# A change to a kernel

A Trainium2 kernel in raw Bass. Each change is traced through the code before it is run; then its result is given, and at the end why.

## The inputs

From the reference program:

~~~python
kernel_name = 'mk_conv_seq_d2_conv_nchw128_03a95c'
~~~

The reference program's inputs, by name, type and shape:

~~~text
x: float32 [32, 128, 64, 64]
L0_conv_od_weight: float32 [4, 128, 1, 3, 3]
L0_conv_fc_w: float32 [16, 128]
L0_conv_bn_gamma: float32 [16]
L0_conv_bn_beta: float32 [16]
L0_conv_bn_mean: float32 [16]
L0_conv_bn_var: float32 [16]
L0_conv_ch_w: float32 [128, 16]
L0_conv_ch_b: float32 [128]
L0_conv_sp_w: float32 [9, 16]
L0_conv_sp_b: float32 [9]
L0_conv_ke_w: float32 [4, 16]
L0_conv_ke_b: float32 [4]
L0_conv_b1_w: float32 [128, 128]
L0_conv_b1_b: float32 [128]
L0_conv_b2_w: float32 [128, 128]
L0_conv_b2_b: float32 [128]
L0_conv_ln_w: float32 [128]
L0_conv_ln_b: float32 [128]
L1_conv_W_in: float32 [128, 512]
L1_conv_conv_w: float32 [256, 2]
L1_conv_conv_b: float32 [256]
L1_conv_W_x: float32 [256, 40]
L1_conv_W_dt: float32 [8, 256]
L1_conv_b_dt: float32 [256]
L1_conv_A_log: float32 [256, 16]
L1_conv_D: float32 [256]
L1_conv_W_out: float32 [256, 128]
L1_conv_gn_gamma: float32 [128]
L1_conv_gn_beta: float32 [128]
~~~

## The kernel

This version passes the check below. Parts that the changes do not touch are left out, as marked.

~~~python
from contextlib import ExitStack
import concourse.bass as bass
import concourse.mybir as mybir
import numpy as np
F32 = mybir.dt.float32
BF16 = mybir.dt.bfloat16
ALU = mybir.AluOpType
ACT = mybir.ActivationFunctionType
AX = mybir.AxisListType
LN_EXP = "natural_log_exp_and_others"
P = 128
H = W = 64
L = H * W
T = 512
CH = L // T
ROWS = T // W
DI = 2
NS = 16
DSUB = P // NS
SUB = 2 * P // DSUB
SLOTS = SUB // 2
QUADS = SUB // 4
R = 8
NDBL = R + 2 * NS
KK = 4
AA = 16
TAPS = 9
HQ = 4
RD = 4
RX = 3
BN_EPS, LN_EPS, GN_EPS = 1e-5, 1e-6, 1e-5
GROUPS = 4
NJ = 4
NQ = NS // NJ
DG = 4
DW = P // DG
QUADS = DI * NQ
NT = QUADS * DG
RA = 3
HQ = 4
DK = 2
PE_XH, PE_DBL, PE_DT, PE_OUT, PE_Z = (3, 4), 8, 10, 15, 17
PE_CONV = (5, 6, 7, 9, 11, 12, 13, 14, 16)
PE_Y, PE_GC, PE_VAR = 21, 26, 28
ACT_XH, ACT_DBL, ACT_SP, ACT_OUT, ACT_Z = 5, 9, (11, 12, 13), 16, 18
ACT_CONV, ACT_GELU, ACT_SQ, ACT_RSTD = 20, 22, 27, 29
DVE_NORM, DVE_Y1, DVE_DT, DVE_Y0, DVE_GATE = 1, 9, 14, 23, 25
POOL_DTX = 4
GN_STATS, GN_SUM, GN_MOM, GN_RSTD, GN_SCALE, GN_SILU, GN_ADD = 18, 22, 23, 24, 26, 29, (30, 31)
def subgroup(i):
    u = i // 2
    return u // 8, 2 * (u % 2) + i % 2, (u % 8) // 2
def bank_age(i):
    return RA if i >= RA else next(NT + i - j for j in range(NT - 1, 0, -1) if j % RA == i % RA)
def build_program(nc, a, out):
    B = a["x"].shape[0]
    x_d = a["x"].rearrange("b c h w -> b c (h w)")
    o_d = out.rearrange("b c h w -> b c (h w)")
    dt_d = nc.dram_tensor("dt_d", [2, DI, P, T], F32, kind="Internal").ap()
    dtx_d = nc.dram_tensor("dtx_d", [2, DI, P, T], F32, kind="Internal").ap()
    bc_d = nc.dram_tensor("bc_d", [2, 2 * NS, T], F32, kind="Internal").ap()
    ctx = ExitStack()
    with ctx:
        def sb(name, shape, dt=F32):
            return ctx.enter_context(nc.sbuf_tensor(name, shape, dt))
        def sem(name):
            return ctx.enter_context(nc.semaphore(name))
# ... lines 68 to 71 left out
        Wz = sb("Wz", [P, 2 * P])
# ... lines 73 to 83 left out
        osum = sb("osum", [P, 2, CH])
# ... lines 85 to 87 left out
        gbuf = sb("gbuf", [P, T])
        sq = sb("sq", [P, T])
        ysb = sq
        xh = sb("xh", [P, 2, DI, T])
        sz = sb("sz", [P, 2, DI, T])
# ... lines 93 to 95 left out
        dtx = sp
        dt_rep = sb("dt_rep", [P, DI, DG, T])
        dtx_rep = sb("dtx_rep", [P, DI, DG, T])
        bc_rep = sb("bc_rep", [P, 2, 2, NQ, T])
        dbx = sb("dbx", [P, 2, DG, T])
        hq = sb("hq", [P, HQ, DG, T])
        carry = sb("carry", [P, QUADS, DG])
        y = sb("y", [P, DI, T])
# ... lines 104 to 112 left out
        ps_a = ctx.enter_context(nc.psum_tensor("ps_a", [P, RA, T], F32))
        ps_b = ctx.enter_context(nc.psum_tensor("ps_b", [P, T], F32))
        ps_acc = ctx.enter_context(nc.psum_tensor("ps_acc", [P, T], F32))
        pp = ctx.enter_context(nc.psum_tensor("pp", [P, 3, T], F32))
        def x1_cols(c, shift=0):
            c = c % CH
            return (x1n if c < 2 else x1)[:, 1 - shift + c * T:1 - shift + (c + 1) * T]
# ... lines 120 to 145 left out
        bc_repd = [sem("bc_repd_even"), sem("bc_repd_odd")]
        n_weights = len(names) + 1 + DI * DG * NJ
        block = ctx.enter_context(nc.Block())
        mm = nc.tensor.matmul
        @block.sync
        def _(sp_e):
# ... lines 152 to 160 left out
            def load_image(b, k):
                sp_e.dma_start(xp[k], x_d[bass.ds(b, 1)].rearrange("o c l -> (o c) l")).then_inc(xpool_loaded[k], 16)
# ... lines 163 to 169 left out
            def load_x(b, c):
                if not (isinstance(b, int) and b * CH + c < 2):
                    sp_e.wait_ge(x1_done, b * CH + c - 1)
                    sp_e.sem_inc(wait_taken, 1)
                r0, r1 = max(ROWS * (c % CH) - 1, 0), min(ROWS * (c % CH + 1) + 1, H)
                d0 = r0 - (ROWS * (c % CH) - 1)
                sp_e.dma_start(xin[:, c % 2, d0 * W:(d0 + r1 - r0) * W],
                               x_d[bass.ds(b + c // CH, 1), :, r0 * W:r1 * W].rearrange("o c l -> (o c) l")
                               ).then_inc(x_loaded[c % 2], 16)
            def spread_bc(b, c):
# ... lines 180 to 183 left out
                if not first:
                    sp_e.wait_ge(cmul_done, (b * CH + c - 1) * QUADS)
                    sp_e.sem_inc(wait_taken, 1)
                sp_e.wait_ge(bc_out, 16 * (b * CH + c + 1))
                sp_e.sem_inc(wait_taken, 1)
                rows = bc_d[c % 2].rearrange("(k m j) t -> k j m t", k=2, m=NQ)
                for k in range(2):
                    for j in range(NJ):
                        sp_e.dma_start(bc_rep[DW * j:DW * j + DW, c % 2, k, :, :],
                                       rows[k, j].unsqueeze(0).to_broadcast([DW, NQ, T])).then_inc(bc_repd[c % 2], 16)
            def spread_dt(b, c, d):
                if d == 0:
                    sp_e.wait_ge(dt_done, b * CH + c + 1)
                    sp_e.sem_inc(wait_taken, 1)
                    sp_e.dma_start(dt_d[c % 2].rearrange("d p t -> p d t"), dt[:]).then_inc(dt_out, 16)
                    sp_e.wait_ge(dt_out, 16 * (b * CH + c + 1))
                    sp_e.sem_inc(wait_taken, 1)
                if not (isinstance(b, int) and b * CH + c == 0):
                    sp_e.wait_ge(exp_done, (b * CH + c - 1) * NT + DG * NQ * (d + 1))
                    sp_e.sem_inc(wait_taken, 1)
                src = dt_d[c % 2, d].rearrange("(g w) t -> w g t", g=DG)
                for j in range(NJ):
                    sp_e.dma_start(dt_rep[DW * j:DW * j + DW, d, :, :], src).then_inc(dt_repd[d], 16)
            def spread_dtx(b, c, d):
                if d == 0:
# ... lines 209 to 211 left out
                    sp_e.wait_ge(dtx_out, 16 * (b * CH + c + 1))
                    sp_e.sem_inc(wait_taken, 1)
                if not (isinstance(b, int) and b * CH + c == 0):
                    sp_e.wait_ge(bmul_dve, (b * CH + c - 1) * QUADS + NQ * (d + 1))
                    sp_e.sem_inc(wait_taken, 1)
                    sp_e.wait_ge(bmul_pool, (b * CH + c - 1) * QUADS + NQ * (d + 1))
                    sp_e.sem_inc(wait_taken, 1)
                src = dtx_d[c % 2, d].rearrange("(g w) t -> w g t", g=DG)
                for j in range(NJ):
                    sp_e.dma_start(dtx_rep[DW * j:DW * j + DW, d, :, :], src).then_inc(dtx_repd[d], 16)
            def store(b):
                for k in range(4):
                    sp_e.wait_ge(fin_done, b * 4 + k + 1)
                    sp_e.sem_inc(wait_taken, 1)
                    sp_e.dma_start(o_d[bass.ds(b, 1), :, k * (L // 4):(k + 1) * (L // 4)].rearrange("o c l -> (o c) l"),
                                   o[:, k * (L // 4):(k + 1) * (L // 4)]).then_inc(stored, 16)
            def chunk(b, c, end):
                if c + 2 < end:
                    load_x(b, c + 2)
                if c + 1 < end:
                    spread_bc(b, c + 1)
                    spread_dt(b, c + 1, 0)
                    spread_dtx(b, c + 1, 0)
                    spread_dt(b, c + 1, 1)
                    spread_dtx(b, c + 1, 1)
                if c == CH:
                    store(b)
# ... lines 239 to 255 left out
        def _(pe):
# ... lines 257 to 266 left out
            def conv(b, c, t0, t1):
                taps = [4, 0, 1, 2, 3, 5, 6, 7, 8]
                rows = xin[:, c % 2, :].rearrange("p (r w) -> p r w", w=W)
                acc = pp[:, 2, :].rearrange("p (r w) -> p r w", w=W)
                for n in range(t0, t1):
                    kh, kw = divmod(taps[n], 3)
                    ra, rb = (1 if c % CH == 0 and kh == 0 else 0), (ROWS - 1 if c % CH == CH - 1 and kh == 2 else ROWS)
                    ca, cb = (1 if kw == 0 else 0), (W - 1 if kw == 2 else W)
                    last = mm(acc[:, ra:rb, ca:cb], diag[:, taps[n], :], rows[:, ra + kh:rb + kh, ca + kw - 1:cb + kw - 1],
                              start=(n == 0), stop=(n == TAPS - 1))
                if t1 == TAPS:
                    last.then_inc(conv_done, 1)
            def step_conv(b, c, t0, t1):
                if t0 == 0:
                    pe.wait_ge(x_loaded[c % 2], 16 * (b * (CH // 2) + c // 2 + 1))
                    if c % CH == 0:
                        pe.wait_ge(diag_ready, b + c // CH + 1)
                    if not (isinstance(b, int) and b * CH + c == 0):
                        pe.wait_ge(t2_done, b * CH + c)
                conv(b, c, t0, t1)
            def step_y(b, c):
                pe.wait_ge(y_evac, b * CH + c + 1)
                if not (isinstance(b, int) and b * CH + c == 0):
                    pe.wait_ge(z_done, b * CH + c)
                mm(pp[:, 2, :], w["b1T"][:], ysb[:], start=True, stop=True)
                mm(pp[:, 0, :], w["b2T"][:], ysb[:], start=True, stop=True).then_inc(y12_done, 1)
            def step_gc(b, c):
                pe.wait_ge(g_done, b * CH + c + 1)
                mm(pp[:, 2, :], w["center"][:], gbuf[:], start=True, stop=True).then_inc(gc_done, 1)
            def step_var(b, c):
                pe.wait_ge(sq_done, b * CH + c + 1)
                mm(pp[:, 0, :], w["ones"][:], sq[:], start=True, stop=True).then_inc(var_done, 1)
            def step_xh(b, c, d):
                if d == 0:
                    pe.wait_ge(x1_done, b * CH + c + 1)
                mm(pp[:, d, :], W_taps[:, 1, d * P:(d + 1) * P], x1_cols(c), start=True, stop=False)
                mm(pp[:, d, :], W_taps[:, 0, d * P:(d + 1) * P], x1_cols(c, shift=1), start=False,
                   stop=True).then_inc(xh_mm, 1)
            def step_dbl(b, c):
                pe.wait_ge(xh_done, 2 * (b * CH + c + 1))
                for d in range(DI):
                    last = mm(pp[0:NDBL, 0, :], w["Wx"][:, d, :], xh[:, c % 2, d, :], start=(d == 0), stop=(d == 1))
                last.then_inc(dbl_mm, 1)
            def step_dt(b, c):
                pe.wait_ge(dbl_done, b * CH + c + 1)
                for d in range(DI):
                    last = mm(pp[:, d, :], w["wdt"][:, d * P:(d + 1) * P], dbl[0:NDBL + 1, c % 2, :], start=True, stop=True)
                last.then_inc(dt_mm, 1)
            def step_z(b, c):
                for d in (1, 0):
                    if d == 1:
                        pe.wait_ge(dt_done, b * CH + c + 1)
                    elif not (isinstance(b, int) and b * CH + c < 2):
                        pe.wait_ge(o_done, b * CH + c - 1)
                    last = mm(pp[:, d, :], Wz[:, d * P:(d + 1) * P], x1_cols(c), start=True, stop=True)
                last.then_inc(z_mm, 1)
            def step_out(b, c, alone=False):
                pe.wait_ge(yz_done, 2 * (b * CH + c + 1))
                if not alone:
                    pe.wait_ge(dt_done, b * CH + c + 3)
                for d in range(DI):
                    last = mm(pp[:, 0, :], w["Wout"][:, d, :], y[:, d, :], start=(d == 0), stop=(d == 1))
                last.then_inc(out_mm, 1)
            def group_sums(b):
                pe.wait_ge(gst_done, b + 1)
                mm(pp[:, 1, 0:2], w["gblock"][:], gst[:], start=True, stop=True).then_inc(gmm_done, 1)
            def select_b(b, c, q):
                n = (b * CH + c) * QUADS + q
                pe.wait_ge(dbl_done, b * CH + c + 1)
                if not (isinstance(n, int) and n == 0):
                    pe.wait_ge(bmul_dve, n)
                mm(ps_b[:], bsel[:, q % NQ, :], dbl[0:NDBL + 1, c % 2, :], start=True, stop=True).then_inc(bsel_mm, 1)
            def sum_states(b, c, q):
                n = (b * CH + c) * QUADS + q
                if q % NQ == 0:
                    d = q // NQ
                    if not (isinstance(n, int) and n == 0):
                        pe.wait_ge(yz_done, (b * CH + c) * DI + d)
                    pe.wait_ge(xh_done, 2 * (b * CH + c + 1))
                    mm(ps_acc[:], D_diag[:, d, :], xh[:, c % 2, d, :], start=True, stop=False, skip_group_check=True)
                pe.wait_ge(cmul_done, n + 1)
                for g in range(DG):
                    last = mm(ps_acc[DW * g:DW * g + DW, :], dsum[:], hq[:, q % HQ, g, :], start=False,
                              stop=(q % NQ == NQ - 1), skip_group_check=True)
                last.then_inc(sum_done, 1)
            def chunk(b, c, end):
                for u in range(NT):
                    s, g = divmod(u, DG)
                    if g == 0:
                        if s >= 2:
                            sum_states(b, c, s - 2)
                        elif c:
                            sum_states(b, c - 1, s + QUADS - 2)
                    if c and u == PE_OUT:
                        step_out(b, c - 1, alone=c + 1 >= end)
                    if c + 1 < end:
                        for d in range(DI):
                            if u == PE_XH[d]:
                                step_xh(b, c + 1, d)
                        if u == PE_DBL:
                            step_dbl(b, c + 1)
                        if u == PE_DT:
                            step_dt(b, c + 1)
                        if u == PE_Z:
                            step_z(b, c + 1)
                    if c + 2 < end:
                        for k in range(TAPS):
                            if u == PE_CONV[k]:
                                step_conv(b, c + 2, k, k + 1)
                        if u == PE_Y:
                            step_y(b, c + 2)
                        if u == PE_GC:
                            step_gc(b, c + 2)
                        if u == PE_VAR:
                            step_var(b, c + 2)
                    if c == CH and u == GN_SUM:
                        pe.wait_ge(z_done, b * CH + CH + 2)
                        group_sums(b)
                    if g == 3:
                        if s + 2 < QUADS:
                            select_b(b, c, s + 2)
                        elif c + 1 < end:
                            select_b(b, c + 1, s + 2 - QUADS)
            step_conv(0, 0, 0, TAPS)
            step_y(0, 0)
            step_gc(0, 0)
            step_var(0, 0)
            step_xh(0, 0, 0)
            step_xh(0, 0, 1)
            step_dbl(0, 0)
            step_dt(0, 0)
            step_z(0, 0)
            step_conv(0, 1, 0, TAPS)
            step_y(0, 1)
            step_gc(0, 1)
            step_var(0, 1)
            select_b(0, 0, 0)
            select_b(0, 0, 1)
            chunk(0, 0, CH + 3)
            with pe.Fori(0, B - 1, 1) as b:
                for c in range(1, CH + 1):
# ... lines 408 to 411 left out
            sum_states(B - 1, CH - 1, QUADS - 1)
            pe.wait_ge(o_done, B * CH - 1)
            step_out(B - 1, CH - 1, alone=True)
            group_sums(B - 1)
        @block.scalar
        def _(act):
            A = nc.scalar.activation
# ... lines 419 to 433 left out
            def evac_conv(b, c):
                act.wait_ge(conv_done, b * CH + c + 1)
                A(ysb[:], pp[:, 2, :], ACT.Copy).then_inc(y_evac, 1)
            def gelu(b, c):
                act.wait_ge(y12_done, b * CH + c + 1)
                A(gbuf[:], pp[:, 2, :], ACT.Gelu, bias=w["vec0"][:, 0:1]).then_inc(gelu_done, 1)
            def square(b, c):
                act.wait_ge(gc_done, b * CH + c + 1)
                A(sq[:], pp[:, 2, :], ACT.Square).then_inc(sq_done, 1)
            def rstd(b, c):
                act.wait_ge(var_done, b * CH + c + 1)
                A(sq[:], pp[:, 0, :], ACT.Ln, bias=eps[:, 1:2]).then_inc(lnv_done, 1)
                act.wait_ge(lnv_done, b * CH + c + 1)
                A(sq[:], sq[:], ACT.Exp, scale=-0.5).then_inc(rstd_done, 1)
            def silu_xh(b, c, d):
                act.wait_ge(xh_mm, 2 * (b * CH + c) + d + 1)
                A(xh[:, c % 2, d, :], pp[:, d, :], ACT.Silu, bias=w["cb"][:, d:d + 1]).then_inc(xh_done, 1)
            def evac_dbl(b, c):
                act.wait_ge(dbl_mm, b * CH + c + 1)
                if not (isinstance(b, int) and b * CH + c < 2):
                    act.wait_ge(bc_out, 16 * (b * CH + c - 1))
                    act.wait_ge(bsel_mm, (b * CH + c - 1) * QUADS)
                A(dbl[0:NDBL, c % 2, :], pp[0:NDBL, 0, :], ACT.Copy).then_inc(dbl_done, 1)
            def softplus_tail(b, c, k):
                if k == 0:
                    act.wait_ge(dt_mm, b * CH + c + 1)
                    if not (isinstance(b, int) and b * CH + c == 0):
                        act.wait_ge(dtx_out, 16 * (b * CH + c))
                    A(sp[:], pp[:, 0:2, :], ACT.Abs).then_inc(sp_done, 1)
                else:
                    act.wait_ge(sp_done, 3 * (b * CH + c) + k)
                    if k == 1:
                        A(sp[:], sp[:], ACT.Exp, scale=-1.0).then_inc(sp_done, 1)
                    else:
                        A(sp[:], sp[:], ACT.Ln, bias=1.0).then_inc(sp_done, 1)
            def silu_z(b, c):
                act.wait_ge(z_mm, b * CH + c + 1)
                A(sz[:, c % 2, :, :], pp[:, 0:2, :], ACT.Silu).then_inc(z_done, 1)
            def evac_out(b, c):
                act.wait_ge(out_mm, b * CH + c + 1)
                if c == 0:
                    act.wait_ge(stored, 64 * b + 16)
                A(o[:, c * T:(c + 1) * T], pp[:, 0, :], ACT.Identity, accum_out=osum[:, 0, c:c + 1])
                A(y[:, 0, :], pp[:, 0, :], ACT.Square, accum_out=osum[:, 1, c:c + 1]).then_inc(o_done, 1)
            def decay(b, c, i):
                n = (b * CH + c) * NT + i
                q, g = divmod(i, DG)
                if i % (DG * NQ) == 0:
                    act.wait_ge(dt_repd[q // NQ], 16 * NJ * (b * CH + c + 1))
                if not (isinstance(n, int) and n < RA):
                    act.wait_ge(scan_done, n - bank_age(i) + 1)
                A(ps_a[:, i % RA, :], dt_rep[:, q // NQ, g, :], ACT.Exp,
                  scale=A_neg[:, q // NQ, q % NQ, g:g + 1]).then_inc(exp_done, 1)
            def keep_carry(b, c, q):
                n = (b * CH + c) * QUADS + q
                act.wait_ge(scan_done, DG * (n + 1))
                A(carry[:, q, :].unsqueeze(2), hq[:, q % HQ, :, T - 1:T], ACT.Copy).then_inc(carry_done, 1)
            def group_rstd(b):
                act.wait_ge(gmv_done, 3 * b + 3)
                A(gmv[:, 2:3], gmv[:, 2:3], ACT.Ln, bias=eps[:, 2:3]).then_inc(grs_done, 1)
                act.wait_ge(grs_done, 2 * b + 1)
                A(gmv[:, 3:4], gmv[:, 2:3], ACT.Exp, scale=-0.5).then_inc(grs_done, 1)
            def group_silu(b):
                act.wait_ge(gsc_done, 3 * b + 3)
                for k in range(4):
                    piece = o[:, k * (L // 4):(k + 1) * (L // 4)]
                    A(piece, piece, ACT.Silu, scale=gmv[:, 4:5], bias=gmv[:, 5:6]).then_inc(silu_done, 1)
                act.preload_act_table_set(LN_EXP)
            def chunk(b, c, end):
                for u in range(NT):
                    s, g = divmod(u, DG)
                    if g == 0:
                        if s:
                            keep_carry(b, c, s - 1)
                        elif c:
                            keep_carry(b, c - 1, QUADS - 1)
                    if u + RA < NT:
                        decay(b, c, u + RA)
                    elif c + 1 < end:
                        decay(b, c + 1, u + RA - NT)
                    if c and u == ACT_OUT:
                        evac_out(b, c - 1)
                    if c + 1 < end:
                        if u == ACT_XH:
                            silu_xh(b, c + 1, 0)
                            silu_xh(b, c + 1, 1)
                            act.preload_act_table_set(LN_EXP)
                        if u == ACT_DBL:
                            evac_dbl(b, c + 1)
                        for k in range(3):
                            if u == ACT_SP[k]:
                                softplus_tail(b, c + 1, k)
                        if u == ACT_Z:
                            silu_z(b, c + 1)
                            act.preload_act_table_set(LN_EXP)
                    if c + 2 < end:
                        if u == ACT_CONV:
                            evac_conv(b, c + 2)
                        if u == ACT_GELU:
                            gelu(b, c + 2)
                            act.preload_act_table_set(LN_EXP)
                        if u == ACT_SQ:
                            square(b, c + 2)
                        if u == ACT_RSTD:
                            rstd(b, c + 2)
                    if c == CH and u == GN_RSTD:
                        group_rstd(b)
                    if c == CH and u == GN_SILU:
                        group_silu(b)
# ... lines 543 to 552 left out
            evac_dbl(0, 0)
            for k in range(3):
                softplus_tail(0, 0, k)
            silu_z(0, 0)
            evac_conv(0, 1)
            gelu(0, 1)
            act.preload_act_table_set(LN_EXP)
# ... lines 560 to 574 left out
        def _(dve):
# ... lines 576 to 622 left out
            dve.wait_ge(t_done, n)
            v.tensor_tensor(wts[:], wts[:], spke[:, :, 0:9], ALU.mult).then_inc(t_done, 1)
            dve.wait_ge(t_done, n + 1)
            v.tensor_tensor(wts[:], wts[:], kmx.unsqueeze(2).to_broadcast([P, B, TAPS]), ALU.mult).then_inc(t_done, 1)
            setup_t = n + 2
            v.tensor_scalar(A_neg[:], A_neg[:], -1.0, None, ALU.mult)
# ... lines 629 to 633 left out
            def gate(b, c):
                dve.wait_ge(gelu_done, b * CH + c + 1)
                v.scalar_tensor_tensor(gbuf[:], pp[:, 0, :], w["vec0"][:, 1:2], gbuf[:], ALU.add, ALU.mult).then_inc(g_done, 1)
            def norm(b, c):
                dve.wait_ge(rstd_done, b * CH + c + 1)
                v.scalar_tensor_tensor(gbuf[:], pp[:, 2, :], w["vec0"][:, 2:3], sq[:], ALU.mult, ALU.mult).then_inc(t2_done, 1)
            def add_input(b, c):
                dve.wait_ge(t2_done, b * CH + c + 1)
                v.scalar_tensor_tensor(x1_cols(c), gbuf[:], w["vec0"][:, 3:4],
                                       xin[:, c % 2, W:W + T], ALU.add, ALU.add).then_inc(x1_done, 1)
            def softplus(b, c):
                dve.wait_ge(sp_done, 3 * (b * CH + c + 1))
                if not (isinstance(b, int) and b * CH + c == 0):
                    dve.wait_ge(dt_out, 16 * (b * CH + c))
                v.scalar_tensor_tensor(dt[:], pp[:, 0:2, :], 0.0, sp[:], ALU.max, ALU.add).then_inc(dt_done, 1)
            def y_gate(b, c, d):
                dve.wait_ge(sum_done, (b * CH + c) * QUADS + NQ * (d + 1))
                dve.wait_ge(z_done, b * CH + c + 1)
                if d == 0 and not (isinstance(b, int) and b * CH + c == 0):
                    dve.wait_ge(o_done, b * CH + c)
                v.tensor_tensor(y[:, d, :], ps_acc[:], sz[:, c % 2, d, :], ALU.mult).then_inc(yz_done, 1)
            def weigh_inputs(b, c, q):
                n = (b * CH + c) * QUADS + q
                d = q // NQ
                dve.wait_ge(bsel_mm, n + 1)
                if q % NQ == 0:
                    dve.wait_ge(dtx_repd[d], 16 * NJ * (b * CH + c + 1))
                if not (isinstance(n, int) and n < 2):
                    dve.wait_ge(scan_done, DG * (n - 1))
                v.tensor_tensor(dbx[:, q % 2, 0:DK, :], dtx_rep[:, d, 0:DK, :],
                                ps_b[:].unsqueeze(1).to_broadcast([P, DK, T]), ALU.mult).then_inc(bmul_dve, 1)
            def scan(b, c, i):
                q, g = divmod(i, DG)
                m = (b * CH + c) * QUADS + q
                if g == 0:
                    dve.wait_ge(bmul_dve, m + 1)
                    if not (isinstance(m, int) and m < HQ):
                        dve.wait_ge(sum_done, m - HQ + 1)
                    if c % CH:
                        dve.wait_ge(carry_done, m - QUADS + 1)
                if g == DK:
                    dve.wait_ge(bmul_pool, m + 1)
                dve.wait_ge(exp_done, (b * CH + c) * NT + i + 1)
                v.tensor_tensor_scan(hq[:, q % HQ, g, :], ps_a[:, i % RA, :], dbx[:, q % 2, g, :],
                                     carry[:, q, g:g + 1] if c % CH else 0.0, ALU.mult, ALU.add).then_inc(scan_done, 1)
            def make_diag(b):
                v.tensor_tensor(diag[:], w["ident"][:].unsqueeze(1).to_broadcast([P, TAPS, P]),
                                wts[:, bass.ds(b, 1), :].rearrange("p o k -> p (o k)").unsqueeze(2).to_broadcast([P, TAPS, P]),
                                ALU.mult).then_inc(diag_ready, 1)
            def group_stats(b):
                dve.wait_ge(o_done, b * CH + CH)
                v.tensor_reduce(gst[:].unsqueeze(2), osum[:], AX.X, ALU.add).then_inc(gst_done, 1)
            def group_moments(b):
                dve.wait_ge(gmm_done, b + 1)
                v.tensor_copy(gmv[:, 0:2], pp[:, 1, 0:2]).then_inc(gmv_done, 1)
                dve.wait_ge(gmv_done, 3 * b + 1)
                v.scalar_tensor_tensor(gmv[:, 2:3], gmv[:, 0:1], gmv[:, 0:1], gmv[:, 1:2], ALU.mult,
                                       ALU.subtract).then_inc(gmv_done, 1)
                dve.wait_ge(gmv_done, 3 * b + 2)
                v.tensor_scalar(gmv[:, 2:3], gmv[:, 2:3], -1.0, 0.0, ALU.mult, ALU.max).then_inc(gmv_done, 1)
            def group_scale(b):
                dve.wait_ge(grs_done, 2 * b + 2)
                v.tensor_tensor(gmv[:, 4:5], gmv[:, 3:4], w["gn"][:, 0:1], ALU.mult).then_inc(gsc_done, 1)
                dve.wait_ge(gsc_done, 3 * b + 1)
                v.tensor_tensor(gmv[:, 5:6], gmv[:, 0:1], gmv[:, 4:5], ALU.mult).then_inc(gsc_done, 1)
                dve.wait_ge(gsc_done, 3 * b + 2)
                v.tensor_tensor(gmv[:, 5:6], w["gn"][:, 1:2], gmv[:, 5:6], ALU.subtract).then_inc(gsc_done, 1)
            def add_residual(b, k):
                s = slice(k * (L // 4), (k + 1) * (L // 4))
                dve.wait_ge(silu_done, 4 * b + k + 1)
                v.tensor_tensor(o[:, s], o[:, s], x1[:, 1 + s.start:1 + s.stop], ALU.add).then_inc(fin_done, 1)
            def keep_next(done):
                if done is not None:
                    dve.wait_ge(fin_done, done)
                v.tensor_copy(x1[:, 1:1 + 2 * T], x1n[:, 1:1 + 2 * T])
            def chunk(b, c, end):
                for u in range(NT):
                    s, g = divmod(u, DG)
                    scan(b, c, u)
                    if g == 1:
                        if s + 1 < QUADS:
                            weigh_inputs(b, c, s + 1)
                        elif c + 1 < end:
                            weigh_inputs(b, c + 1, 0)
                    if c and u == DVE_Y1:
                        y_gate(b, c - 1, 1)
                    if u == DVE_Y0:
                        y_gate(b, c, 0)
                    if c + 1 < end:
                        if u == DVE_NORM:
                            norm(b, c + 1)
                            add_input(b, c + 1)
                        if u == DVE_DT:
                            softplus(b, c + 1)
                    if c + 2 < end:
                        if u == DVE_GATE:
                            gate(b, c + 2)
                        if c == CH - 2 and u == 0:
                            dve.wait_ge(conv_done, b * CH + CH)
                            make_diag(b + 1)
                    if c == CH:
                        if u == GN_STATS:
                            group_stats(b)
                        if u == GN_MOM:
                            group_moments(b)
                        if u == GN_SCALE:
                            group_scale(b)
                        if u == GN_ADD[0]:
                            add_residual(b, 0)
                            add_residual(b, 1)
                        if u == GN_ADD[1]:
                            add_residual(b, 2)
                            add_residual(b, 3)
                            keep_next(4 * b + 4)
# ... lines 748 to 768 left out
        def _(pool):
            g = nc.gpsimd
            def dt_x(b, c):
                pool.wait_ge(dt_done, b * CH + c + 1)
                pool.wait_ge(xh_done, 2 * (b * CH + c + 1))
                g.tensor_tensor(dtx[:], dt[:], xh[:, c % 2, :, :], ALU.mult).then_inc(dtx_done, 1)
            def weigh_inputs(b, c, q):
                n = (b * CH + c) * QUADS + q
                d = q // NQ
                if q == 0:
                    pool.wait_ge(bc_repd[c % 2], 16 * 2 * NJ * (b * (CH // 2) + c // 2 + 1))
                if q % NQ == 0:
                    pool.wait_ge(dtx_repd[d], 16 * NJ * (b * CH + c + 1))
                if not (isinstance(n, int) and n < 2):
                    pool.wait_ge(scan_done, DG * (n - 1))
                g.tensor_tensor(dbx[:, q % 2, DK:DG, :], dtx_rep[:, d, DK:DG, :],
                                bc_rep[:, c % 2, 0, q % NQ, :].unsqueeze(1).to_broadcast([P, DG - DK, T]),
                                ALU.mult).then_inc(bmul_pool, 1)
            def weigh_states(b, c, q):
                n = (b * CH + c) * QUADS + q
                quad = hq[:, q % HQ, :, :]
                pool.wait_ge(carry_done, n + 1)
                g.tensor_tensor(quad, quad, bc_rep[:, c % 2, 1, q % NQ, :].unsqueeze(1).to_broadcast([P, DG, T]),
                                ALU.mult).then_inc(cmul_done, 1)
            def chunk(b, c, end):
                for s in range(QUADS):
                    if s + 1 < QUADS:
                        weigh_inputs(b, c, s + 1)
                    elif c + 1 < end:
                        weigh_inputs(b, c + 1, 0)
                    if s:
                        weigh_states(b, c, s - 1)
                    elif c:
                        weigh_states(b, c - 1, QUADS - 1)
                    if c + 1 < end and s == POOL_DTX:
                        dt_x(b, c + 1)
            pool.wait_ge(batch_done, 1)
            dt_x(0, 0)
            weigh_inputs(0, 0, 0)
            chunk(0, 0, CH + 3)
            with pool.Fori(0, B - 1, 1) as b:
                for c in range(1, CH + 1):
# ... lines 811 to 858 left out
def kernel(**inputs):
    import concourse.bacc as _bacc
    from concourse.bass_utils import run_bass_kernel_spmd as _run
    arrays = _layout(inputs)
    nc = _bacc.Bacc("TRN2", target_bir_lowering=False, num_devices=1)
    args = {n: nc.dram_tensor(f"in_{n}", v.shape, mybir.dt.from_np(v.dtype), kind="ExternalInput").ap()
            for n, v in arrays.items()}
    out = nc.dram_tensor("out", arrays["x"].shape, F32, kind="ExternalOutput").ap()
    build_program(nc, args, out)
    r = _run(nc, [{f"in_{n}": v for n, v in arrays.items()}], core_ids=[0])
    return r.results[0]["out"]
~~~

## The check

Each version is built for the chip and then run in the instruction-level simulator with its race detector on. The run must end, and the outputs must be finite and agree with the reference within bounds. A version can fail by a data race, a semaphore race, a deadlock, NaN or inf, wrong values, a read of memory that it has not written, or a refusal by the build. The simulator fills memory that was never written with NaN and refuses most reads of bytes that still belong to an earlier tile. The race detector takes semaphore waits and drains, with what follows from them, as order. Queue order serves between TensorE's matmuls and transposes, except in the row-tile case below; on another engine it does not order a compute instruction's write after an earlier compute instruction's read, whatever the distance. It also counts as data races, when nothing orders them, two engines on one PSUM bank and 32-partition quadrant, reads included; two matmuls from different row tiles of one tiling mode into one bank and quadrant; and two Pool instructions in which different Q7 cores both read or both write the same 16 partitions, the cores being counted from each operand's start partition. A wait on an engine's compute instruction covers its earlier compute instructions. Most reads of SBUF or PSUM bytes last written under another tensor's name are refused, padding included.

## Change 1, to the kernel above

~~~diff
--- before.py
+++ after.py
@@ -38,20 +38,22 @@
 NT = QUADS * DG
 RA = 3
 HQ = 4
-DK = 2
-PE_XH, PE_DBL, PE_DT, PE_OUT, PE_Z = (3, 4), 8, 10, 15, 17
-PE_CONV = (5, 6, 7, 9, 11, 12, 13, 14, 16)
-PE_Y, PE_GC, PE_VAR = 21, 26, 28
-ACT_XH, ACT_DBL, ACT_SP, ACT_OUT, ACT_Z = 5, 9, (11, 12, 13), 16, 18
-ACT_CONV, ACT_GELU, ACT_SQ, ACT_RSTD = 20, 22, 27, 29
-DVE_NORM, DVE_Y1, DVE_DT, DVE_Y0, DVE_GATE = 1, 9, 14, 23, 25
+NB = 2
+PE_XH, PE_Z, PE_DBL, PE_DT, PE_OUT = (1, 2), (3, 5), 8, 12, 18
+PE_CONV = (8, 9, 10, 11, 13, 14, 15, 16, 17)
+PE_Y, PE_GC, PE_VAR = 19, 25, 28
+ACT_XZ, ACT_DBL, ACT_SP, ACT_OUT = 5, 10, (13, 14, 15), 23
+ACT_CONV, ACT_GELU, ACT_SQ, ACT_RSTD = 18, 21, 27, 30
+DVE_NORM, DVE_Y1, DVE_DT, DVE_Y0, DVE_GATE = 0, 8, 17, 24, 25
 POOL_DTX = 4
-GN_STATS, GN_SUM, GN_MOM, GN_RSTD, GN_SCALE, GN_SILU, GN_ADD = 18, 22, 23, 24, 26, 29, (30, 31)
+GN_STATS, GN_SUM, GN_MOM, GN_RSTD, GN_SCALE, GN_SILU, GN_ADD = 24, 25, 26, 27, 28, 29, (30, 31)
 def subgroup(i):
     u = i // 2
     return u // 8, 2 * (u % 2) + i % 2, (u % 8) // 2
 def bank_age(i):
     return RA if i >= RA else next(NT + i - j for j in range(NT - 1, 0, -1) if j % RA == i % RA)
+def slot(q):
+    return 1 + q // 2 % 2 if q % 2 else 0
 def build_program(nc, a, out):
     B = a["x"].shape[0]
     x_d = a["x"].rearrange("b c h w -> b c (h w)")
@@ -96,8 +98,9 @@
         dtx = sp
         dt_rep = sb("dt_rep", [P, DI, DG, T])
         dtx_rep = sb("dtx_rep", [P, DI, DG, T])
-        bc_rep = sb("bc_rep", [P, 2, 2, NQ, T])
-        dbx = sb("dbx", [P, 2, DG, T])
+        b_rep = sb("b_rep", [P, 2, NB, T])
+        c_rep = sb("c_rep", [P, 2, NQ, T])
+        dbx = sb("dbx", [P, 3, DG, T])
         hq = sb("hq", [P, HQ, DG, T])
         carry = sb("carry", [P, QUADS, DG])
         y = sb("y", [P, DI, T])
@@ -187,10 +190,12 @@
                 sp_e.wait_ge(bc_out, 16 * (b * CH + c + 1))
                 sp_e.sem_inc(wait_taken, 1)
                 rows = bc_d[c % 2].rearrange("(k m j) t -> k j m t", k=2, m=NQ)
-                for k in range(2):
-                    for j in range(NJ):
-                        sp_e.dma_start(bc_rep[DW * j:DW * j + DW, c % 2, k, :, :],
-                                       rows[k, j].unsqueeze(0).to_broadcast([DW, NQ, T])).then_inc(bc_repd[c % 2], 16)
+                for j in range(NJ):
+                    sp_e.dma_start(b_rep[DW * j:DW * j + DW, c % 2, :, :],
+                                   rows[0, j, 1::2, :].unsqueeze(0).to_broadcast([DW, NB, T])).then_inc(bc_repd[c % 2], 16)
+                for j in range(NJ):
+                    sp_e.dma_start(c_rep[DW * j:DW * j + DW, c % 2, :, :],
+                                   rows[1, j].unsqueeze(0).to_broadcast([DW, NQ, T])).then_inc(bc_repd[c % 2], 16)
             def spread_dt(b, c, d):
                 if d == 0:
                     sp_e.wait_ge(dt_done, b * CH + c + 1)
@@ -212,9 +217,9 @@
                     sp_e.wait_ge(dtx_out, 16 * (b * CH + c + 1))
                     sp_e.sem_inc(wait_taken, 1)
                 if not (isinstance(b, int) and b * CH + c == 0):
-                    sp_e.wait_ge(bmul_dve, (b * CH + c - 1) * QUADS + NQ * (d + 1))
-                    sp_e.sem_inc(wait_taken, 1)
-                    sp_e.wait_ge(bmul_pool, (b * CH + c - 1) * QUADS + NQ * (d + 1))
+                    sp_e.wait_ge(bmul_dve, (b * CH + c - 1) * (QUADS // 2) + 2 * (d + 1))
+                    sp_e.sem_inc(wait_taken, 1)
+                    sp_e.wait_ge(bmul_pool, (b * CH + c - 1) * (QUADS // 2) + 2 * (d + 1))
                     sp_e.sem_inc(wait_taken, 1)
                 src = dtx_d[c % 2, d].rearrange("(g w) t -> w g t", g=DG)
                 for j in range(NJ):
@@ -281,13 +286,13 @@
                     pe.wait_ge(x_loaded[c % 2], 16 * (b * (CH // 2) + c // 2 + 1))
                     if c % CH == 0:
                         pe.wait_ge(diag_ready, b + c // CH + 1)
-                    if not (isinstance(b, int) and b * CH + c == 0):
-                        pe.wait_ge(t2_done, b * CH + c)
+                    if not (isinstance(b, int) and b * CH + c < 2):
+                        pe.wait_ge(z_done, 2 * (b * CH + c - 1))
                 conv(b, c, t0, t1)
             def step_y(b, c):
                 pe.wait_ge(y_evac, b * CH + c + 1)
                 if not (isinstance(b, int) and b * CH + c == 0):
-                    pe.wait_ge(z_done, b * CH + c)
+                    pe.wait_ge(dt_done, b * CH + c)
                 mm(pp[:, 2, :], w["b1T"][:], ysb[:], start=True, stop=True)
                 mm(pp[:, 0, :], w["b2T"][:], ysb[:], start=True, stop=True).then_inc(y12_done, 1)
             def step_gc(b, c):
@@ -299,11 +304,15 @@
             def step_xh(b, c, d):
                 if d == 0:
                     pe.wait_ge(x1_done, b * CH + c + 1)
+                elif not (isinstance(b, int) and b * CH + c < 3):
+                    pe.wait_ge(o_done, b * CH + c - 2)
                 mm(pp[:, d, :], W_taps[:, 1, d * P:(d + 1) * P], x1_cols(c), start=True, stop=False)
                 mm(pp[:, d, :], W_taps[:, 0, d * P:(d + 1) * P], x1_cols(c, shift=1), start=False,
                    stop=True).then_inc(xh_mm, 1)
             def step_dbl(b, c):
                 pe.wait_ge(xh_done, 2 * (b * CH + c + 1))
+                if not (isinstance(b, int) and b * CH + c == 0):
+                    pe.wait_ge(z_done, 2 * (b * CH + c))
                 for d in range(DI):
                     last = mm(pp[0:NDBL, 0, :], w["Wx"][:, d, :], xh[:, c % 2, d, :], start=(d == 0), stop=(d == 1))
                 last.then_inc(dbl_mm, 1)
@@ -312,26 +321,26 @@
                 for d in range(DI):
                     last = mm(pp[:, d, :], w["wdt"][:, d * P:(d + 1) * P], dbl[0:NDBL + 1, c % 2, :], start=True, stop=True)
                 last.then_inc(dt_mm, 1)
-            def step_z(b, c):
-                for d in (1, 0):
-                    if d == 1:
-                        pe.wait_ge(dt_done, b * CH + c + 1)
-                    elif not (isinstance(b, int) and b * CH + c < 2):
-                        pe.wait_ge(o_done, b * CH + c - 1)
-                    last = mm(pp[:, d, :], Wz[:, d * P:(d + 1) * P], x1_cols(c), start=True, stop=True)
-                last.then_inc(z_mm, 1)
+            def step_z(b, c, d, alone=False):
+                if d == 0:
+                    pe.wait_ge(x1_done, b * CH + c + 1 + (0 if alone else 1))
+                elif not alone:
+                    pe.wait_ge(xh_done, 2 * (b * CH + c + 1) + 1)
+                mm(pp[:, 2 - 2 * d, :], Wz[:, d * P:(d + 1) * P], x1_cols(c), start=True, stop=True).then_inc(z_mm, 1)
             def step_out(b, c, alone=False):
                 pe.wait_ge(yz_done, 2 * (b * CH + c + 1))
                 if not alone:
                     pe.wait_ge(dt_done, b * CH + c + 3)
+                else:
+                    pe.wait_ge(o_done, b * CH + c)
                 for d in range(DI):
-                    last = mm(pp[:, 0, :], w["Wout"][:, d, :], y[:, d, :], start=(d == 0), stop=(d == 1))
+                    last = mm(pp[:, 1, :], w["Wout"][:, d, :], y[:, d, :], start=(d == 0), stop=(d == 1))
                 last.then_inc(out_mm, 1)
             def group_sums(b):
                 pe.wait_ge(gst_done, b + 1)
                 mm(pp[:, 1, 0:2], w["gblock"][:], gst[:], start=True, stop=True).then_inc(gmm_done, 1)
             def select_b(b, c, q):
-                n = (b * CH + c) * QUADS + q
+                n = (b * CH + c) * (QUADS // 2) + q // 2
                 pe.wait_ge(dbl_done, b * CH + c + 1)
                 if not (isinstance(n, int) and n == 0):
                     pe.wait_ge(bmul_dve, n)
@@ -352,7 +361,19 @@
             def chunk(b, c, end):
                 for u in range(NT):
                     s, g = divmod(u, DG)
-                    if g == 0:
+                    if g == 0 and s % 2 == 0:
+                        if s + 2 < QUADS:
+                            select_b(b, c, s + 2)
+                        elif c + 1 < end:
+                            select_b(b, c + 1, 0)
+                    if c + 1 < end:
+                        for d in range(DI):
+                            if u == PE_XH[d]:
+                                step_xh(b, c + 1, d)
+                    for d in range(DI):
+                        if u == PE_Z[d]:
+                            step_z(b, c, d, alone=c + 1 >= end)
+                    if g == 2:
                         if s >= 2:
                             sum_states(b, c, s - 2)
                         elif c:
@@ -360,15 +381,10 @@
                     if c and u == PE_OUT:
                         step_out(b, c - 1, alone=c + 1 >= end)
                     if c + 1 < end:
-                        for d in range(DI):
-                            if u == PE_XH[d]:
-                                step_xh(b, c + 1, d)
                         if u == PE_DBL:
                             step_dbl(b, c + 1)
                         if u == PE_DT:
                             step_dt(b, c + 1)
-                        if u == PE_Z:
-                            step_z(b, c + 1)
                     if c + 2 < end:
                         for k in range(TAPS):
                             if u == PE_CONV[k]:
@@ -380,13 +396,7 @@
                         if u == PE_VAR:
                             step_var(b, c + 2)
                     if c == CH and u == GN_SUM:
-                        pe.wait_ge(z_done, b * CH + CH + 2)
                         group_sums(b)
-                    if g == 3:
-                        if s + 2 < QUADS:
-                            select_b(b, c, s + 2)
-                        elif c + 1 < end:
-                            select_b(b, c + 1, s + 2 - QUADS)
             step_conv(0, 0, 0, TAPS)
             step_y(0, 0)
             step_gc(0, 0)
@@ -395,13 +405,11 @@
             step_xh(0, 0, 1)
             step_dbl(0, 0)
             step_dt(0, 0)
-            step_z(0, 0)
             step_conv(0, 1, 0, TAPS)
             step_y(0, 1)
             step_gc(0, 1)
             step_var(0, 1)
             select_b(0, 0, 0)
-            select_b(0, 0, 1)
             chunk(0, 0, CH + 3)
             with pe.Fori(0, B - 1, 1) as b:
                 for c in range(1, CH + 1):
@@ -452,7 +460,7 @@
                 act.wait_ge(dbl_mm, b * CH + c + 1)
                 if not (isinstance(b, int) and b * CH + c < 2):
                     act.wait_ge(bc_out, 16 * (b * CH + c - 1))
-                    act.wait_ge(bsel_mm, (b * CH + c - 1) * QUADS)
+                    act.wait_ge(bsel_mm, (b * CH + c - 1) * (QUADS // 2))
                 A(dbl[0:NDBL, c % 2, :], pp[0:NDBL, 0, :], ACT.Copy).then_inc(dbl_done, 1)
             def softplus_tail(b, c, k):
                 if k == 0:
@@ -466,15 +474,15 @@
                         A(sp[:], sp[:], ACT.Exp, scale=-1.0).then_inc(sp_done, 1)
                     else:
                         A(sp[:], sp[:], ACT.Ln, bias=1.0).then_inc(sp_done, 1)
-            def silu_z(b, c):
-                act.wait_ge(z_mm, b * CH + c + 1)
-                A(sz[:, c % 2, :, :], pp[:, 0:2, :], ACT.Silu).then_inc(z_done, 1)
+            def silu_z(b, c, d):
+                act.wait_ge(z_mm, 2 * (b * CH + c) + d + 1)
+                A(sz[:, c % 2, d, :], pp[:, 2 - 2 * d, :], ACT.Silu).then_inc(z_done, 1)
             def evac_out(b, c):
                 act.wait_ge(out_mm, b * CH + c + 1)
                 if c == 0:
                     act.wait_ge(stored, 64 * b + 16)
-                A(o[:, c * T:(c + 1) * T], pp[:, 0, :], ACT.Identity, accum_out=osum[:, 0, c:c + 1])
-                A(y[:, 0, :], pp[:, 0, :], ACT.Square, accum_out=osum[:, 1, c:c + 1]).then_inc(o_done, 1)
+                A(o[:, c * T:(c + 1) * T], pp[:, 1, :], ACT.Identity, accum_out=osum[:, 0, c:c + 1])
+                A(y[:, 0, :], pp[:, 1, :], ACT.Square, accum_out=osum[:, 1, c:c + 1]).then_inc(o_done, 1)
             def decay(b, c, i):
                 n = (b * CH + c) * NT + i
                 q, g = divmod(i, DG)
@@ -513,19 +521,19 @@
                         decay(b, c + 1, u + RA - NT)
                     if c and u == ACT_OUT:
                         evac_out(b, c - 1)
-                    if c + 1 < end:
-                        if u == ACT_XH:
+                    if u == ACT_XZ:
+                        if c + 1 < end:
                             silu_xh(b, c + 1, 0)
                             silu_xh(b, c + 1, 1)
-                            act.preload_act_table_set(LN_EXP)
+                        silu_z(b, c, 0)
+                        silu_z(b, c, 1)
+                        act.preload_act_table_set(LN_EXP)
+                    if c + 1 < end:
                         if u == ACT_DBL:
                             evac_dbl(b, c + 1)
                         for k in range(3):
                             if u == ACT_SP[k]:
                                 softplus_tail(b, c + 1, k)
-                        if u == ACT_Z:
-                            silu_z(b, c + 1)
-                            act.preload_act_table_set(LN_EXP)
                     if c + 2 < end:
                         if u == ACT_CONV:
                             evac_conv(b, c + 2)
@@ -553,7 +561,6 @@
             evac_dbl(0, 0)
             for k in range(3):
                 softplus_tail(0, 0, k)
-            silu_z(0, 0)
             evac_conv(0, 1)
             gelu(0, 1)
             act.preload_act_table_set(LN_EXP)
@@ -636,10 +643,10 @@
                 v.scalar_tensor_tensor(gbuf[:], pp[:, 0, :], w["vec0"][:, 1:2], gbuf[:], ALU.add, ALU.mult).then_inc(g_done, 1)
             def norm(b, c):
                 dve.wait_ge(rstd_done, b * CH + c + 1)
-                v.scalar_tensor_tensor(gbuf[:], pp[:, 2, :], w["vec0"][:, 2:3], sq[:], ALU.mult, ALU.mult).then_inc(t2_done, 1)
+                v.scalar_tensor_tensor(pp[:, 2, :], pp[:, 2, :], w["vec0"][:, 2:3], sq[:], ALU.mult, ALU.mult).then_inc(t2_done, 1)
             def add_input(b, c):
                 dve.wait_ge(t2_done, b * CH + c + 1)
-                v.scalar_tensor_tensor(x1_cols(c), gbuf[:], w["vec0"][:, 3:4],
+                v.scalar_tensor_tensor(x1_cols(c), pp[:, 2, :], w["vec0"][:, 3:4],
                                        xin[:, c % 2, W:W + T], ALU.add, ALU.add).then_inc(x1_done, 1)
             def softplus(b, c):
                 dve.wait_ge(sp_done, 3 * (b * CH + c + 1))
@@ -648,33 +655,31 @@
                 v.scalar_tensor_tensor(dt[:], pp[:, 0:2, :], 0.0, sp[:], ALU.max, ALU.add).then_inc(dt_done, 1)
             def y_gate(b, c, d):
                 dve.wait_ge(sum_done, (b * CH + c) * QUADS + NQ * (d + 1))
-                dve.wait_ge(z_done, b * CH + c + 1)
+                dve.wait_ge(z_done, 2 * (b * CH + c) + d + 1)
                 if d == 0 and not (isinstance(b, int) and b * CH + c == 0):
                     dve.wait_ge(o_done, b * CH + c)
                 v.tensor_tensor(y[:, d, :], ps_acc[:], sz[:, c % 2, d, :], ALU.mult).then_inc(yz_done, 1)
             def weigh_inputs(b, c, q):
-                n = (b * CH + c) * QUADS + q
                 d = q // NQ
-                dve.wait_ge(bsel_mm, n + 1)
+                dve.wait_ge(bsel_mm, (b * CH + c) * (QUADS // 2) + q // 2 + 1)
                 if q % NQ == 0:
                     dve.wait_ge(dtx_repd[d], 16 * NJ * (b * CH + c + 1))
+                n = (b * CH + c) * QUADS + q
                 if not (isinstance(n, int) and n < 2):
                     dve.wait_ge(scan_done, DG * (n - 1))
-                v.tensor_tensor(dbx[:, q % 2, 0:DK, :], dtx_rep[:, d, 0:DK, :],
-                                ps_b[:].unsqueeze(1).to_broadcast([P, DK, T]), ALU.mult).then_inc(bmul_dve, 1)
+                v.tensor_tensor(dbx[:, slot(q), :, :], dtx_rep[:, d, :, :],
+                                ps_b[:].unsqueeze(1).to_broadcast([P, DG, T]), ALU.mult).then_inc(bmul_dve, 1)
             def scan(b, c, i):
                 q, g = divmod(i, DG)
                 m = (b * CH + c) * QUADS + q
                 if g == 0:
-                    dve.wait_ge(bmul_dve, m + 1)
+                    dve.wait_ge(bmul_pool if q % 2 else bmul_dve, (b * CH + c) * (QUADS // 2) + q // 2 + 1)
                     if not (isinstance(m, int) and m < HQ):
                         dve.wait_ge(sum_done, m - HQ + 1)
                     if c % CH:
                         dve.wait_ge(carry_done, m - QUADS + 1)
-                if g == DK:
-                    dve.wait_ge(bmul_pool, m + 1)
                 dve.wait_ge(exp_done, (b * CH + c) * NT + i + 1)
-                v.tensor_tensor_scan(hq[:, q % HQ, g, :], ps_a[:, i % RA, :], dbx[:, q % 2, g, :],
+                v.tensor_tensor_scan(hq[:, q % HQ, g, :], ps_a[:, i % RA, :], dbx[:, slot(q), g, :],
                                      carry[:, q, g:g + 1] if c % CH else 0.0, ALU.mult, ALU.add).then_inc(scan_done, 1)
             def make_diag(b):
                 v.tensor_tensor(diag[:], w["ident"][:].unsqueeze(1).to_broadcast([P, TAPS, P]),
@@ -710,7 +715,7 @@
                 for u in range(NT):
                     s, g = divmod(u, DG)
                     scan(b, c, u)
-                    if g == 1:
+                    if g == 1 and s % 2:
                         if s + 1 < QUADS:
                             weigh_inputs(b, c, s + 1)
                         elif c + 1 < end:
@@ -775,36 +780,33 @@
             def weigh_inputs(b, c, q):
                 n = (b * CH + c) * QUADS + q
                 d = q // NQ
-                if q == 0:
+                if q == 1:
                     pool.wait_ge(bc_repd[c % 2], 16 * 2 * NJ * (b * (CH // 2) + c // 2 + 1))
-                if q % NQ == 0:
+                if q % NQ == 1:
                     pool.wait_ge(dtx_repd[d], 16 * NJ * (b * CH + c + 1))
-                if not (isinstance(n, int) and n < 2):
-                    pool.wait_ge(scan_done, DG * (n - 1))
-                g.tensor_tensor(dbx[:, q % 2, DK:DG, :], dtx_rep[:, d, DK:DG, :],
-                                bc_rep[:, c % 2, 0, q % NQ, :].unsqueeze(1).to_broadcast([P, DG - DK, T]),
+                if not (isinstance(n, int) and n < 4):
+                    pool.wait_ge(scan_done, DG * (n - 3))
+                g.tensor_tensor(dbx[:, slot(q), :, :], dtx_rep[:, d, :, :],
+                                b_rep[:, c % 2, q % NQ // 2, :].unsqueeze(1).to_broadcast([P, DG, T]),
                                 ALU.mult).then_inc(bmul_pool, 1)
             def weigh_states(b, c, q):
                 n = (b * CH + c) * QUADS + q
                 quad = hq[:, q % HQ, :, :]
                 pool.wait_ge(carry_done, n + 1)
-                g.tensor_tensor(quad, quad, bc_rep[:, c % 2, 1, q % NQ, :].unsqueeze(1).to_broadcast([P, DG, T]),
+                g.tensor_tensor(quad, quad, c_rep[:, c % 2, q % NQ, :].unsqueeze(1).to_broadcast([P, DG, T]),
                                 ALU.mult).then_inc(cmul_done, 1)
             def chunk(b, c, end):
                 for s in range(QUADS):
-                    if s + 1 < QUADS:
+                    if s % 2 == 0:
                         weigh_inputs(b, c, s + 1)
-                    elif c + 1 < end:
-                        weigh_inputs(b, c + 1, 0)
+                    if c + 1 < end and s == POOL_DTX:
+                        dt_x(b, c + 1)
                     if s:
                         weigh_states(b, c, s - 1)
                     elif c:
                         weigh_states(b, c - 1, QUADS - 1)
-                    if c + 1 < end and s == POOL_DTX:
-                        dt_x(b, c + 1)
             pool.wait_ge(batch_done, 1)
             dt_x(0, 0)
-            weigh_inputs(0, 0, 0)
             chunk(0, 0, CH + 3)
             with pool.Fori(0, B - 1, 1) as b:
                 for c in range(1, CH + 1):
~~~

### Trace

1. Hunks in order.
 - Constants: `DK` goes, `NB = 2` and `slot(q)` arrive, and the step positions move.
 - Buffers: `bc_rep` splits into `b_rep` and `c_rep`; `dbx` gets 3 slots.
 - Sync: `spread_bc` sends only odd B rows; `spread_dtx` counts `bmul_*` at 4 per chunk.
 - PE: new waits in `step_conv`, `step_y`, `step_xh`, `step_dbl`; `step_z` runs per half, one chunk later, in pp banks 2 and 0; `step_out` moves to bank 1; `select_b` only for even q.
 - ACT: `silu_z` per half at u=5; `evac_out` reads bank 1 at u=23.
 - DVE: `norm` writes bank 2 in place; even quads are weighed whole on DVE.
 - Pool: odd quads are weighed whole; `dt_x` precedes `weigh_states`.

2. Space. The old `bc_rep` is 2·2·4·512·4 = 32 KiB and `dbx` 16 KiB. The new sizes are 8 + 16 + 24 = 48 KiB, so the total is unchanged.

3. B and C rows. `rows[0, j, 1::2, :]` gives m=1,3, shape [2, T], matching `NB`. Pool reads `q % NQ // 2`: q=1→0, 3→1, 5→0, 7→1, which are the right rows. There are 4 + 4 DMAs, 128 increments, equal to `16 * 2 * NJ`. `c_rep` is first read by `weigh_states(c,0)` at s=1, after Pool waited on `bc_repd` at q==1, s=0. For reuse, `spread_bc` waits for `cmul_done` of chunk c-2, and Pool's earlier input weighing is covered by that wait. Part of `spread_bc` is left out.

4. `dbx` slots. Even q uses 0; q=1,5 use 1; q=3,7 use 2. May Pool overwrite an unread slot? It waits `scan_done, DG * (n - 3)`, so quads 0..n-4 are scanned, and the previous holder is exactly n-4. DVE's slot 0 was held by n-2 and `DG * (n - 1)` covers it. The scan waits for `bmul_pool if q % 2 else bmul_dve` at 4c + q//2 + 1; q=5 gives 4c+3, the third odd quad. The removed `g == DK` wait is therefore replaced.

5. `ps_b`. PE issues select 2, 4, 6 and next 0 at u=0, 8, 16, 24. Select for q=2 has n=4c+1 and waits `bmul_dve` 4c+1, which is q=0, weighed at u=29 of the previous chunk. DVE wants q=2 at u=5, q=4 at 13, q=6 at 21 and next 0 at 29; each select precedes. `evac_dbl` waits `bsel_mm` at 4(c-1), all selects through c-2. `spread_dtx` waits 4(c-1)+2(d+1) on both counters, which are the two even and two odd quads of that half.

6. Bank 2. Order: conv(c+2), `evac_conv`, b1T, gelu, center, square, `norm`, `add_input`, z half 0, `silu_z`. Does z overwrite before `add_input` has read? In chunk c it waits `x1_done` c+2, which is `add_input(c+1)`. Does conv overwrite z? conv(c+2) waits `z_done` 2(c+1), both halves of chunk c. In the last chunk z waits only for x1; its predecessor is `silu_z(CH-2,0)`, and PE's `step_dbl(CH-1)` already waited `z_done` 2(CH-1). conv(0,1) skips the wait, but PE passed `x1_done` 1 in `step_xh(0,0,0)`. `norm` writes fp32 with one PSUM input, which the Trainium skill's PSUM page permits VectorE; `add_input` waits `t2_done`.

7. Bank 0. xh half 0 at u=1 waits `x1_done`, after rstd's read through `norm`. z half 1 at u=5 waits `xh_done` 2(c+1)+1, the first silu of chunk c+1. dbl at u=8 waits `xh_done` and `z_done` 2(c+1). dt waits `dbl_done`. `step_y(c+2)` waits `dt_done` c+2, the softplus of c+1; var follows `gate` through `g_done`, gc and `sq_done`. In the last chunk z half 1 follows softplus(CH-1); `step_out(CH-3)` in the chunk before waited `dt_done` CH, so it is ordered.

8. Bank 1. `step_out(c-1)` at u=18 waits `dt_done` c+2, so softplus has read. Next, xh half 1 of chunk c+2 waits `o_done` c, which is `evac_out(c-1)`. The exemption below 3 is checked at c'=2: `chunk(0,0)` has no `step_out`, and `x1_done` 3 follows softplus(1) on DVE. `group_sums` in chunk CH follows `gst_done`, thus `evac_out`; `group_moments` at u=26 reads it, and the next xh waits for an `x1_done` issued later on DVE. The lone `step_out` waits `o_done`.

9. SBUF reuse by moved steps. `sz[c % 2]` rewritten at chunk c: `y_gate(c-2,1)` precedes `step_out(c-2)` on PE, which precedes z(c). `gbuf`: gelu waits `y12_done`, after PE read it in gc. `sq` as `ysb`: `evac_conv(c+2)` follows conv, which follows `x1_done` of c+1. z now reads x1 later: for c%CH<2 from `x1n`, which `keep_next` only reads, and the next image's `add_input` is chunks away. `evac_out`'s write of `y[:, 0, :]` follows `out_mm`, and `y_gate(c,0)` waits `o_done` c.

10. Deadlock, middle chunk. ACT u=5 needs PE u=5, which needs `silu_xh(c+1,0)`, placed first at ACT u=5, and DVE u=0. PE u=12 needs ACT u=10; ACT u=13 needs PE u=12. DVE u=17 needs ACT u=15; PE u=18 needs DVE u=17; ACT u=23 needs PE u=18; DVE u=24 needs ACT u=23 and PE's sum 3 at u=22; PE u=26 needs DVE u=24. Of these, all but the pair at u=5, which that placement orders, point backward in u.

11. Pool's `dt_x` before `weigh_states(3)`: it waits for DVE u=17. Before that, scans need sum 0 (PE u=10, cmul at s=1) and exps already 3 ahead. Sum 3 is needed only at u=28 by scan 7 and at u=24 by `y_gate`. `weigh_inputs(5)` comes ahead of `dt_x`, so scan 5 at u=20 is fed. No cycle.

12. Chunk CH: stats DVE 24, sums PE 25, moments DVE 26, rstd ACT 27, scale DVE 28, silu ACT 29, residual 30. At PE u=25 `step_gc` needs `gate` at DVE u=25, whose gelu is at ACT 21. The chain is forward. The removed `z_done` wait guarded bank 1, now covered by step 8.

13. Prologue. The z of chunk 0 moves into `chunk(0,0)`; `step_y(0,1)` waits `dt_done` 1, from softplus(0,0). DVE and ACT prologue lines are partly left out; no printed line contradicts them. DVE needs only q=0 there, and one select is issued.

14. Forecast: the riskiest new access is z half 0 into bank 2 directly after `add_input`, closed by `x1_done` c+2 and by conv's `z_done` wait. No fault was found; the residue is the left-out prologue lines. The version should pass.

Verdict before the run: it passes the check (chance of passing: 88 in 100).

### Result

The version passed the check. It also gave the right result on a Trainium2 chip.

## Why change 1 passed

A near version failed with a data race:

~~~text
RaceCondition: Single-core race (core 0)
WRITE(dbx) without proper synchronization with prior op READ(dbx) which is DVE instruction #49, but this WRITE is only synchronized with DVE instructions through #48.
Prior Instruction I-6150 : DVE TensorScalarPtr wait:S[exp_done]>=4 out=[dt.float32@hq_set+1536:[[8192, 128], [1, 512]]] in=[dt.float32@ps_a_set:[[1536, 128], [1, 512]], 0, dt.float32@dbx_set+1536:[[6144, 128], [1, 512]]] op0=AluOpType.mult reverse0=False op1=AluOpType.add reverse1=False apply_transpose=False is_tensor_scalar_addr=False is_scalar_tensor_tensor=True is_tensor_tensor_scan=True negate_second_output=False  update:S[scan_done]++1
[cut]
~~~

From that version to this one:

~~~diff
--- before.py
+++ after.py
@@ -665,4 +665,7 @@
                 if q % NQ == 0:
                     dve.wait_ge(dtx_repd[d], 16 * NJ * (b * CH + c + 1))
+                n = (b * CH + c) * QUADS + q
+                if not (isinstance(n, int) and n < 2):
+                    dve.wait_ge(scan_done, DG * (n - 1))
                 v.tensor_tensor(dbx[:, slot(q), :, :], dtx_rep[:, d, :, :],
                                 ps_b[:].unsqueeze(1).to_broadcast([P, DG, T]), ALU.mult).then_inc(bmul_dve, 1)
~~~

The whole-quad weighing makes `dbx` slot 0 the narrowest point. `slot(q)` gives every even quad slot 0, and `if g == 1 and s % 2:` issues `weigh_inputs(b, c, 2)` at u=5, two units after quad 0's last scan (i=3), with scans 4 and 5 between. The write covers `dbx[:, slot(q), :, :]`, all four groups that quad 0's scans read.

The near version lacked `dve.wait_ge(scan_done, DG * (n - 1))`. There the newest order came from scan 5: `exp_done` 6 means decay 5, which waited for `scan_done` 3, so only scans 0 to 2 were known finished. The message fits: the read is at `dbx_set+1536`, group 3, with `S[exp_done]>=4`, so it is scan 3; the write is covered through #48 and needs #49. The writer is not named; likely it is the weighing of quad 2.

In the passing version n=2 waits for `scan_done` 4, which is scan 3. The deciding rule is the check's: on an engine other than TensorE, queue order does not order a write after an earlier read. Pool's odd slots get the same cover from `DG * (n - 3)`, since their last holder is n-4. The near version on a chip: not run.

The trace in hindsight. The forecast was right. Step 4 decided it: it named n-2 as slot 0's previous holder and `DG * (n - 1)` as its cover, which is exactly the line the near version lacked. Step 14 ranked z half 0 in bank 2 as the riskiest access, while the near version broke on `dbx`. Step 3 touches the partly left-out `spread_bc`, and step 13 rested on partly left-out DVE and ACT prologue lines; the passing run settles that doubt for the simulator, and the right result on a Trainium2 chip is reported too.

To carry over. When a change remaps the slots of a buffer that one VectorE instruction writes and earlier ones on that engine read, find each slot's previous holder and check that a semaphore wait or an explicit drain covers that holder's last read; the check does not accept queue order there.
